# First version of a two-layer max-aggregation graph convolution with residual layer norm, written as five hand-synchronised engine streams in two main passes and a final scatter

A Trainium2 kernel in raw Bass, reviewed for correctness before it was run.

## The reference

~~~python
import numpy as np
import jax
import jax.numpy as jnp
def _softmax(x, axis=-1):
    return jax.nn.softmax(x, axis=axis)
def _gelu(x):
    return jax.nn.gelu(x, approximate=True)
def _silu(x):
    return jax.nn.silu(x)
def _sigmoid(x):
    return jax.nn.sigmoid(x)
def _layernorm(x, axis=-1, eps=1e-05):
    m = jnp.mean(x, axis=axis, keepdims=True)
    v = jnp.var(x, axis=axis, keepdims=True)
    return (x - m) / jnp.sqrt(v + eps)
def _scatter_add(tgt, idx, src, axis=0):
    return tgt.at[idx].add(src)
def _segment_sum(src, seg, n):
    return jax.ops.segment_sum(src, seg, n)
kernel_name = 'mk_gnn_resnorm_d1_gnn_r64_7cd2ed'
def setup_inputs(seed: int=0):
    np.random.seed(seed)
    _w = jnp.asarray
    def _rec_inputs():
        import jax
        import jax.numpy as jnp
        _gk = jax.random.key(seed)
        x = -0.0001006 + 1 * jax.random.normal(jax.random.fold_in(_gk, 1), (100000, 96), jnp.float32)
        src = jax.random.randint(jax.random.fold_in(_gk, 2), (25000,), 0, 100000, jnp.int32)
        dst = jnp.minimum((100000 * jax.random.uniform(jax.random.fold_in(_gk, 3), (25000,)) ** 2.0).astype(jnp.int32), 99999)
        _o = jnp.argsort(dst, stable=True)
        src = src[_o]
        dst = dst[_o]
        edge_attr_32 = 0.000196303 + 1.00016 * jax.random.normal(jax.random.fold_in(_gk, 11), (25000, 32), jnp.float32)
        return (x, src, dst, edge_attr_32)
    x, src, dst, edge_attr_32 = _rec_inputs()
    def _L0_gnn_setup():
        import jax, jax.numpy as jnp
        import numpy as np
        N, E = (50000, 12500)
        DIN = DOUT = 96
        DE = 32
        def _egnn_conv(x, src, dst, edge_attr, W_msg, W_edge, W_root, b):
            msg = x[src] @ W_msg + edge_attr @ W_edge
            agg = jax.ops.segment_max(msg, dst, num_segments=x.shape[0])
            agg = jnp.where(jnp.isneginf(agg), 0.0, agg)
            return agg + x @ W_root + b
        key = jax.random.key(seed)
        ks = jax.random.split(key, 10)
        rn = lambda k, sh, sc: jax.random.normal(k, sh, jnp.float32) * sc
        return {'X': rn(ks[0], (N, DIN), 1.0), 'edge_index': jax.random.randint(ks[1], (2, E), 0, N, jnp.int32), 'edge_attr': rn(ks[2], (E, DE), 1.0), 'W1_msg': rn(ks[3], (DIN, DOUT), DIN ** (-0.5)), 'W1_edge': rn(ks[4], (DE, DOUT), DE ** (-0.5)), 'W1_root': rn(ks[5], (DIN, DOUT), DIN ** (-0.5)), 'b1': jnp.zeros((DOUT,), jnp.float32), 'W2_msg': rn(ks[6], (DOUT, DOUT), DOUT ** (-0.5)), 'W2_edge': rn(ks[7], (DE, DOUT), DE ** (-0.5)), 'W2_root': rn(ks[8], (DOUT, DOUT), DOUT ** (-0.5)), 'b2': jnp.zeros((DOUT,), jnp.float32)}
    _L0_gnn_all = _L0_gnn_setup()
    _L0_gnn_in = {k: v for k, v in _L0_gnn_all.items() if k in ('W1_msg', 'W1_edge', 'W1_root', 'b1', 'W2_msg', 'W2_edge', 'W2_root', 'b2')}
    del _L0_gnn_all
    return {'x': x, 'src': src, 'dst': dst, 'edge_attr_32': edge_attr_32, 'L0_gnn_W1_msg': _L0_gnn_in['W1_msg'], 'L0_gnn_W1_edge': _L0_gnn_in['W1_edge'], 'L0_gnn_W1_root': _L0_gnn_in['W1_root'], 'L0_gnn_b1': _L0_gnn_in['b1'], 'L0_gnn_W2_msg': _L0_gnn_in['W2_msg'], 'L0_gnn_W2_edge': _L0_gnn_in['W2_edge'], 'L0_gnn_W2_root': _L0_gnn_in['W2_root'], 'L0_gnn_b2': _L0_gnn_in['b2']}
def reference(x, src, dst, edge_attr_32, L0_gnn_W1_msg, L0_gnn_W1_edge, L0_gnn_W1_root, L0_gnn_b1, L0_gnn_W2_msg, L0_gnn_W2_edge, L0_gnn_W2_root, L0_gnn_b2):
    import jax
    import jax.numpy as jnp
    def _L0_gnn_ref(X, edge_index, edge_attr, W1_msg, W1_edge, W1_root, b1, W2_msg, W2_edge, W2_root, b2):
        import jax, jax.numpy as jnp
        import numpy as np
        N, E = (50000, 12500)
        DIN = DOUT = 96
        DE = 32
        def _egnn_conv(x, src, dst, edge_attr, W_msg, W_edge, W_root, b):
            msg = x[src] @ W_msg + edge_attr @ W_edge
            agg = jax.ops.segment_max(msg, dst, num_segments=x.shape[0])
            agg = jnp.where(jnp.isneginf(agg), 0.0, agg)
            return agg + x @ W_root + b
        src, dst = (edge_index[0], edge_index[1])
        c1 = jax.nn.leaky_relu(_egnn_conv(X, src, dst, edge_attr, W1_msg, W1_edge, W1_root, b1))
        c2 = jax.nn.leaky_relu(_egnn_conv(c1, src, dst, edge_attr, W2_msg, W2_edge, W2_root, b2))
        return c2
    edge_index = jnp.stack([src, dst])
    x = _layernorm(x + _L0_gnn_ref(x, edge_index, edge_attr_32, L0_gnn_W1_msg, L0_gnn_W1_edge, L0_gnn_W1_root, L0_gnn_b1, L0_gnn_W2_msg, L0_gnn_W2_edge, L0_gnn_W2_root, L0_gnn_b2), axis=-1)
    return x
_drawn_inputs = setup_inputs
def setup_inputs(seed=0):
    import zlib
    import numpy as np
    out = dict(_drawn_inputs(seed))
    spreads = {'L0_gnn_b1': (0.0, 0.1), 'L0_gnn_b2': (0.0, 0.1)}
    factors = {}
    for name, (base, spread) in spreads.items():
        noise = np.random.default_rng([zlib.crc32(name.encode()), seed]).standard_normal(out[name].shape)
        drawn = base * np.exp(spread * noise) if base else spread * noise
        out[name] = jnp.asarray(drawn.astype(out[name].dtype))
    for name, factor in factors.items():
        out[name] = (out[name] * factor).astype(out[name].dtype)
    return out
~~~

## The kernel

A first version; none has passed the check yet.

The kernel computes every node densely as if it had no incoming edge. In the same slots it processes sorted edges in 49 groups of 512, using a segmented max scan, a bucketed matmul search for each source's last incoming edge, and DRAM tables that carry first-layer results into the second layer. The rows of nodes that do have incoming edges are normalised separately and scattered over the dense output at the end. Each engine runs its own program, with peeled first and last slots, double buffers chosen by parity, and counting semaphores, so that dense and edge work overlap.

~~~python
from contextlib import ExitStack
import concourse.bass as bass
from concourse import mybir
N, E, D, DE = 100000, 25000, 96, 32
P = 128
Q = 4
GE = P * Q
G = -(-E // GE)
EP = G * GE
R = 8
CN = P * R
C = -(-(N + 1) // CN)
NP = C * CN
HR = R // 2
HN = CN // 2
BK = EP // P
FLT_MAX = 3.4028234663852886e38
SLOPE = 0.01
EPS = 1e-5
assert C == 2 * G and G % 2 == 1 and HN == GE and EP > E
ALU = mybir.AluOpType
ACT = mybir.ActivationFunctionType
F32 = mybir.dt.float32
I32 = mybir.dt.int32
class Step:
    def __init__(self, k, o):
        self.n = k * 2 + o
        self.par = o % 2
        self.turn = k + o // 2
    def past(self, d):
        return not isinstance(self.n, int) or self.n > d
def build(nc, xrows, xcols, ea_t, src_q, dst_q, dst_next_q, src_flat, dst_b, dst_prev_b, dst_shift_b,
          w1_msg, w1_edge, w1_root, b1, w2_msg, w2_edge, w2_root, b2, out):
    with ExitStack() as ctx:
        def sb(name, shape, dt=F32):
            return ctx.enter_context(nc.sbuf_tensor(name, shape, dt))
        def sem(name):
            return ctx.enter_context(nc.semaphore(name))
        def sem2(name):
            return [sem(name + "0"), sem(name + "1")]
        table1 = nc.dram_tensor("table1", [EP + 1, D], F32).ap()
        same_run = nc.dram_tensor("same_run", [EP], F32).ap()
        root_src = nc.dram_tensor("root_src", [G, D, GE], F32).ap()
        h1_dst = nc.dram_tensor("h1_dst", [G, D, GE], F32).ap()
        wm = [sb("wm1", [P, D]), sb("wm2", [P, D])]
        wr1 = sb("wr1", [D, D])
        wr2 = sb("wr2", [D + 1, D])
        b1c = sb("b1c", [D, 1])
        ident = sb("ident", [P, P])
        epsc = sb("epsc", [P, 1])
        zrow = sb("zrow", [1, D])
        srci = sb("srci", [P, G * Q], I32)
        dsti = sb("dsti", [P, G * Q], I32)
        dstn = sb("dstn", [P, G * Q], I32)
        srcf = sb("srcf", [P, G * Q])
        nsrcf = sb("nsrcf", [P, G * Q])
        outf = sb("outf", [P, G * Q])
        outi = sb("outi", [P, G * Q], I32)
        aggi = sb("aggi", [P, G * Q], I32)
        n_le = sb("n_le", [P, G * Q])
        n_sg = sb("n_sg", [P, G * Q])
        n_bk = sb("n_bk", [P, G * Q])
        dstb = sb("dstb", [P, BK], I32)
        dstp = sb("dstp", [P, BK], I32)
        dsts = sb("dsts", [P, BK], I32)
        pivot = sb("pivot", [P, 1])
        steps = sb("steps", [P, BK + 1])
        runs = sb("runs", [P, BK])
        idx_s = sb("idx_s", [P, 2, Q], I32)
        idx_d = sb("idx_d", [P, 2, Q], I32)
        idx_o = sb("idx_o", [P, 2, Q], I32)
        junk_v = sb("junk_v", [P, BK])
        junk_a = sb("junk_a", [P, BK])
        XT = sb("XT", [D, 2, CN])
        H1 = sb("H1", [D + 1, 2, HN])
        C2 = sb("C2", [P, 2, HR, D])
        Y = sb("Y", [P, 2, R, D])
        ST = sb("ST", [P, R, 6])
        MV = sb("MV", [P, 2, R, 2])
        SD = sb("SD", [P, 2, R])
        RS = sb("RS", [P, R])
        XG = sb("XG", [P, 2, Q, D])
        XD = sb("XD", [P, 2, Q, D])
        XS = sb("XS", [P, 2, GE])
        XDT = sb("XDT", [D, 2, GE])
        SB = sb("SB", [P, 2, GE], I32)
        GEQ = sb("GEQ", [P, 2, GE])
        RUN = sb("RUN", [D, 2, GE])
        SC = sb("SC", [D, 2, GE])
        RT = sb("RT", [D, 2, GE])
        HD = sb("HD", [D + 1, 2, GE])
        ROW = sb("ROW", [P, 2, Q, D])
        CE = sb("CE", [P, 2, Q, D])
        YE = sb("YE", [P, G * Q, D])
        STE = sb("STE", [P, Q, 6])
        MVE = sb("MVE", [P, 2, Q, 2])
        SDE = sb("SDE", [P, 2, Q])
        RSE = sb("RSE", [P, Q])
        OUTR = sb("OUTR", [P, 2, Q, D])
        def ps(name):
            return ctx.enter_context(nc.psum_tensor(name, [P, 512], F32))
        p_h1, p_c2, p_x = ps("p_h1"), ps("p_c2"), ps("p_x")
        p_src, p_dst, p_msg, p_row, p_look = ps("p_src"), ps("p_dst"), ps("p_msg"), ps("p_row"), ps("p_look")
        def turned(t):
            return t.rearrange("m (q p) -> m p q", q=Q)
        def in_order(t):
            return t.rearrange("m (p q) -> m p q", q=Q)
        def rows4(t):
            return t[:, 0:Q * D].rearrange("p (q f) -> p q f", q=Q)
        weights_in = sem("weights_in")
        index_in = sem("index_in")
        buckets_in = sem("buckets_in")
        xt_in = sem2("xt_in")
        ea_in = sem2("ea_in")
        run_in = sem2("run_in")
        srcs_in = sem2("srcs_in")
        root_in = sem2("root_in")
        hd_in = sem2("hd_in")
        xg_in = sem2("xg_in")
        xd_in = sem2("xd_in")
        runs_out = sem("runs_out")
        zero_out = sem("zero_out")
        row_out = sem2("row_out")
        root_out = sem2("root_out")
        hd_out = sem2("hd_out")
        y_out = sem2("y_out")
        xd_kept = sem2("xd_kept")
        staged = sem2("staged")
        scattered = sem2("scattered")
        const_set = sem("const_set")
        ident_set = sem("ident_set")
        prep = sem("prep")
        runs_set = sem("runs_set")
        look_set = sem("look_set")
        src_set = sem("src_set")
        outi_set = sem("outi_set")
        aggi_set = sem("aggi_set")
        idx_copied = sem("idx_copied")
        h1_mm = sem("h1_mm")
        h1_act = sem("h1_act")
        h1_leaky = sem("h1_leaky")
        x_turned = sem("x_turned")
        c2_mm = sem("c2_mm")
        c2_act = sem("c2_act")
        c2_leaky = sem("c2_leaky")
        y_sum = sem("y_sum")
        stats = sem("stats")
        mean_var = sem("mean_var")
        std = sem("std")
        rstd = sem("rstd")
        y_ready = sem("y_ready")
        src_turned = sem("src_turned")
        dst_turned = sem("dst_turned")
        xs_ready = sem("xs_ready")
        xdt_ready = sem("xdt_ready")
        msg_mm = sem("msg_mm")
        root_mm = sem("root_mm")
        rootd_mm = sem("rootd_mm")
        root_act = sem("root_act")
        geq_ready = sem("geq_ready")
        looked = sem("looked")
        le_counted = sem("le_counted")
        sg_counted = sem("sg_counted")
        scanned = sem("scanned")
        hd_sum = sem("hd_sum")
        hd_ready = sem("hd_ready")
        row_turned = sem("row_turned")
        row_ready = sem("row_ready")
        agg_sum = sem("agg_sum")
        c2e_mm = sem("c2e_mm")
        c2e_act = sem("c2e_act")
        c2e_leaky = sem("c2e_leaky")
        ye_sum = sem("ye_sum")
        stats_e = sem("stats_e")
        mean_var_e = sem("mean_var_e")
        std_e = sem("std_e")
        rstd_e = sem("rstd_e")
        ye_ready = sem("ye_ready")
        block = ctx.enter_context(nc.Block())
        def all_groups(eng, slot, first=0):
            slot(0, 0)
            slot(0, 1)
            with eng.Fori(1, G // 2) as k:
                slot(k, 0)
                slot(k, 1)
            slot(G // 2, 0)
        @block.sync
        def _(sp):
            sp.dma_start(srci[:], src_q).then_inc(index_in, 16)
            sp.dma_start(dsti[:], dst_q).then_inc(index_in, 16)
            sp.dma_start(dstn[:], dst_next_q).then_inc(index_in, 16)
            sp.dma_start(dstb[:], dst_b).then_inc(buckets_in, 16)
            sp.dma_start(dstp[:], dst_prev_b).then_inc(buckets_in, 16)
            sp.dma_start(dsts[:], dst_shift_b).then_inc(buckets_in, 16)
            sp.dma_start(wm[0][0:D, :], w1_msg).then_inc(weights_in, 16)
            sp.dma_start(wm[0][D:P, :], w1_edge).then_inc(weights_in, 16)
            sp.dma_start(wm[1][0:D, :], w2_msg).then_inc(weights_in, 16)
            sp.dma_start(wm[1][D:P, :], w2_edge).then_inc(weights_in, 16)
            sp.dma_start(wr1[:], w1_root).then_inc(weights_in, 16)
            sp.dma_start(wr2[0:D, :], w2_root).then_inc(weights_in, 16)
            sp.dma_start(wr2[D:D + 1, :], b2).then_inc(weights_in, 16)
            sp.dma_start(b1c[:], b1).then_inc(weights_in, 16)
            sp.wait_ge(const_set, 1)
            sp.dma_start(table1[EP:EP + 1, :], zrow[:]).then_inc(zero_out, 16)
            sp.wait_ge(runs_set, 1)
            sp.dma_start(same_run.rearrange("(b j) -> b j", b=P), runs[:]).then_inc(runs_out, 16)
            sp.wait_ge(runs_out, 16)
            def load_dense(c):
                if c.past(1):
                    sp.wait_ge(x_turned, c.n * 2 - 2)
                sp.dma_start(XT[:, c.par, :], xcols[:, bass.ds(c.n * CN, CN)]).then_inc(xt_in[c.par], 16)
            def load_edges(s, g):
                if s.past(1):
                    sp.wait_ge(msg_mm, s.n - 1)
                sp.dma_start(XS[D:P, s.par, :], ea_t[:, bass.ds(g.n * GE, GE)]).then_inc(ea_in[s.par], 16)
                if s.past(1):
                    sp.wait_ge(scanned, s.n - 1)
                sp.dma_start(RUN[:, s.par, :], same_run[bass.ds(g.n * GE, GE)].partition_broadcast(D))\
                  .then_inc(run_in[s.par], 16)
            def store_dense(c):
                sp.wait_ge(y_ready, c.n + 1)
                sp.dma_start(out[bass.ds(c.n * CN, CN), :].rearrange("(p r) f -> p (r f)", p=P),
                             Y[:, c.par, :, :].rearrange("p r f -> p (r f)")).then_inc(y_out[c.par], 16)
            def store_a(g):
                sp.wait_ge(xd_in[g.par], (g.turn + 1) * 16 * Q)
                sp.dma_start(YE[:, bass.ds(g.n * Q, Q), :].rearrange("p q f -> p (q f)"),
                             XD[:, g.par, :, :].rearrange("p q f -> p (q f)")).then_inc(xd_kept[g.par], 16)
                sp.wait_ge(root_act, g.n + 1)
                sp.dma_start(root_src[bass.ds(g.n, 1), :, :].rearrange("g d e -> d (g e)"),
                             RT[:, g.par, :]).then_inc(root_out[g.par], 16)
                sp.wait_ge(hd_ready, g.n + 1)
                sp.dma_start(h1_dst[bass.ds(g.n, 1), :, :].rearrange("g d e -> d (g e)"),
                             HD[0:D, g.par, :]).then_inc(hd_out[g.par], 16)
                sp.wait_ge(row_ready, g.n + 1)
                sp.dma_start(table1[bass.ds(g.n * GE, GE), :].rearrange("(p q) f -> p (q f)", p=P),
                             ROW[:, g.par, :, :].rearrange("p q f -> p (q f)")).then_inc(row_out[g.par], 16)
            def slot_a(k, o):
                s = Step(k, o)
                load_dense(s)
                load_edges(s, s)
                if s.past(1):
                    sp.wait_ge(geq_ready, s.n - 1)
                sp.dma_start(SB[:, s.par, :], src_flat[bass.ds(s.n * GE, GE)].partition_broadcast(P))\
                  .then_inc(srcs_in[s.par], 16)
                if s.past(0):
                    before = Step(k, o - 1)
                    store_a(before)
                    if before.past(0):
                        store_dense(Step(k, o - 2))
            all_groups(sp, slot_a)
            last = Step(G // 2, 0)
            store_a(last)
            for par, turns in ((0, G // 2 + 1), (1, G // 2)):
                sp.wait_ge(root_out[par], 16 * turns)
                sp.wait_ge(hd_out[par], 16 * turns)
            def slot_b(k, o):
                s, g = Step(k, o + G), Step(k, o)
                load_dense(s)
                load_edges(s, g)
                if g.past(1):
                    sp.wait_ge(agg_sum, g.n - 1)
                sp.dma_start(RT[:, g.par, :], root_src[bass.ds(g.n, 1), :, :].rearrange("g d e -> d (g e)"))\
                  .then_inc(root_in[g.par], 16)
                if g.past(1):
                    sp.wait_ge(c2e_mm, g.n - 1)
                sp.dma_start(HD[0:D, g.par, :], h1_dst[bass.ds(g.n, 1), :, :].rearrange("g d e -> d (g e)"))\
                  .then_inc(hd_in[g.par], 16)
                store_dense(Step(k, o + G - 2))
            all_groups(sp, slot_b)
            store_dense(Step(G - 1, 0))
            store_dense(Step(G - 1, 1))
            def slot_c(k, o):
                g = Step(k, o)
                sp.wait_ge(ye_ready, g.n + 1)
                if g.past(1):
                    sp.wait_ge(scattered[g.par], g.turn * 16 * Q)
                sp.dma_start(OUTR[:, g.par, :, :].rearrange("p q f -> p (q f)"),
                             YE[:, bass.ds(g.n * Q, Q), :].rearrange("p q f -> p (q f)")).then_inc(staged[g.par], 16)
            all_groups(sp, slot_c)
            for par in (0, 1):
                sp.wait_ge(y_out[par], 16 * G)
        @block.gpsimd
        def _(pool):
            tick_pool = pool.alloc_register("tick_pool")
            pool.reg_mov(tick_pool, 0)
            pool.memset(zrow[:], 0.0).then_inc(const_set, 1)
            pool.memset(epsc[:], EPS).then_inc(ident_set, 1)
            pool.memset(ident[:], 0.0).then_inc(ident_set, 1)
            pool.wait_ge(ident_set, 2)
            pool.affine_select(out=ident[:], in_=ident[:], compare_op=ALU.not_equal, fill=1.0, base=0,
                               pattern=[[-1, P]], channel_multiplier=1).then_inc(ident_set, 1)
            pool.wait_ge(index_in, 48)
            def gather(to, rows, idx, par, bound, done):
                for q in range(Q):
                    pool.indirect_dma_start(
                        out=to[:, par, q, :], out_offset=None, in_=rows,
                        in_offset=bass.IndirectOffsetOnAxis(ap=idx[:, par, q:q + 1], axis=0),
                        bounds_check=bound, oob_is_err=False).then_inc(done[par], 16)
            def slot_a(k, o):
                g = Step(k, o)
                if g.past(1):
                    pool.wait_ge(xg_in[g.par], g.turn * 16 * Q)
                    pool.wait_ge(xd_in[g.par], g.turn * 16 * Q)
                pool.tensor_copy(idx_s[:, g.par, :], srci[:, bass.ds(g.n * Q, Q)]).then_inc(idx_copied, 1)
                pool.tensor_copy(idx_d[:, g.par, :], dsti[:, bass.ds(g.n * Q, Q)]).then_inc(idx_copied, 1)
                if g.past(1):
                    pool.wait_ge(src_turned, g.n - 1)
                pool.wait_ge(idx_copied, g.n * 2 + 2)
                pool.reg_add(tick_pool, tick_pool, 1)
                gather(XG, xrows, idx_s, g.par, NP - 1, xg_in)
                if g.past(1):
                    pool.wait_ge(xd_kept[g.par], g.turn * 16)
                    pool.wait_ge(dst_turned, g.n - 1)
                pool.reg_add(tick_pool, tick_pool, 1)
                gather(XD, xrows, idx_d, g.par, NP - 1, xd_in)
            all_groups(pool, slot_a)
            for par, turns in ((0, G // 2 + 1), (1, G // 2)):
                pool.wait_ge(row_out[par], 16 * turns)
            pool.wait_ge(zero_out, 16)
            pool.wait_ge(aggi_set, 1)
            def slot_b(k, o):
                s, g = Step(k, o + G), Step(k, o)
                pool.wait_ge(xg_in[s.par], s.turn * 16 * Q)
                pool.tensor_copy(idx_s[:, s.par, :], aggi[:, bass.ds(g.n * Q, Q)]).then_inc(idx_copied, 1)
                pool.wait_ge(idx_copied, g.n + 2 * G + 1)
                pool.wait_ge(src_turned, s.n - 1)
                pool.reg_add(tick_pool, tick_pool, 1)
                gather(XG, table1, idx_s, s.par, EP, xg_in)
            all_groups(pool, slot_b)
            for par in (0, 1):
                pool.wait_ge(y_out[par], 16 * G)
            pool.wait_ge(outi_set, 1)
            def slot_c(k, o):
                g = Step(k, o)
                if g.past(1):
                    pool.wait_ge(scattered[g.par], g.turn * 16 * Q)
                pool.tensor_copy(idx_o[:, g.par, :], outi[:, bass.ds(g.n * Q, Q)]).then_inc(idx_copied, 1)
                pool.wait_ge(idx_copied, g.n + 3 * G + 1)
                pool.wait_ge(staged[g.par], (g.turn + 1) * 16)
                pool.reg_add(tick_pool, tick_pool, 1)
                for q in range(Q):
                    pool.indirect_dma_start(
                        out=out, out_offset=bass.IndirectOffsetOnAxis(ap=idx_o[:, g.par, q:q + 1], axis=0),
                        in_=OUTR[:, g.par, q, :], in_offset=None,
                        bounds_check=NP - 1, oob_is_err=False).then_inc(scattered[g.par], 16)
            all_groups(pool, slot_c)
            for par, turns in ((0, G // 2 + 1), (1, G // 2)):
                pool.wait_ge(scattered[par], 16 * Q * turns)
        @block.tensor
        def _(pe):
            pe.wait_ge(weights_in, 128)
            pe.wait_ge(ident_set, 3)
            def h1_half(c, h):
                if h == 0:
                    pe.wait_ge(xt_in[c.par], (c.turn + 1) * 16)
                if c.past(0) or h:
                    pe.wait_ge(h1_act, c.n * 2 + h)
                pe.matmul(p_h1[0:D, :], wr1[:], XT[:, c.par, h * HN:(h + 1) * HN], start=True, stop=True)\
                  .then_inc(h1_mm, 1)
            def c2_half(c, h):
                if c.past(0) or h:
                    pe.wait_ge(y_sum, c.n * 2 + h)
                for r in range(HR):
                    last = pe.transpose(p_x[:, r * D:(r + 1) * D],
                                        XT[:, c.par, h * HN + r * P:h * HN + (r + 1) * P], ident[0:D, 0:D])
                last.then_inc(x_turned, 1)
                pe.wait_ge(h1_leaky, c.n * 2 + h + 1)
                if c.past(0) or h:
                    pe.wait_ge(c2_leaky, c.n * 2 + h)
                for r in range(HR):
                    last = pe.matmul(p_c2[:, r * D:(r + 1) * D], H1[:, h, r * P:(r + 1) * P], wr2[:],
                                     start=True, stop=True)
                last.then_inc(c2_mm, 1)
            def look_up(g, j):
                if g.past(0) or j:
                    pe.wait_ge(le_counted, g.n * 2 + j)
                    pe.wait_ge(sg_counted, g.n * 2 + j)
                for i in range(2):
                    q = 2 * j + i
                    last = pe.matmul(p_look[:, i * (BK + 1):(i + 1) * (BK + 1)], GEQ[:, g.par, q::Q], steps[:],
                                     start=True, stop=True)
                last.then_inc(looked, 1)
            def turn_group(src, par, to, done):
                for q in range(Q):
                    last = pe.transpose(to[0:D, q * P:(q + 1) * P], src[:, par, q, :], ident[:])
                last.then_inc(done, 1)
            def slot_a(k, o):
                g = Step(k, o)
                pe.wait_ge(xg_in[g.par], (g.turn + 1) * 16 * Q)
                if g.past(0):
                    pe.wait_ge(root_act, g.n)
                turn_group(XG, g.par, p_src, src_turned)
                pe.wait_ge(xd_in[g.par], (g.turn + 1) * 16 * Q)
                if g.past(0):
                    pe.wait_ge(hd_sum, g.n)
                turn_group(XD, g.par, p_dst, dst_turned)
                h1_half(g, 0)
                pe.wait_ge(geq_ready, g.n + 1)
                pe.wait_ge(look_set, 1)
                look_up(g, 0)
                pe.wait_ge(xs_ready, g.n + 1)
                pe.wait_ge(ea_in[g.par], (g.turn + 1) * 16)
                if g.past(0):
                    pe.wait_ge(scanned, g.n)
                pe.matmul(p_msg[0:D, :], wm[0][:], XS[:, g.par, :], start=True, stop=True).then_inc(msg_mm, 1)
                pe.matmul(p_src[0:D, :], wr1[:], XS[0:D, g.par, :], start=True, stop=True).then_inc(root_mm, 1)
                pe.wait_ge(xdt_ready, g.n + 1)
                pe.matmul(p_dst[0:D, :], wr1[:], XDT[:, g.par, :], start=True, stop=True).then_inc(rootd_mm, 1)
                c2_half(g, 0)
                h1_half(g, 1)
                look_up(g, 1)
                pe.wait_ge(scanned, g.n + 1)
                if g.past(0):
                    pe.wait_ge(row_ready, g.n)
                for q in range(Q):
                    last = pe.transpose(p_row[:, q * D:(q + 1) * D], SC[:, g.par, q::Q], ident[0:D, 0:D])
                last.then_inc(row_turned, 1)
                c2_half(g, 1)
            all_groups(pe, slot_a)
            pe.wait_ge(root_act, G)
            pe.wait_ge(row_ready, G)
            def slot_b(k, o):
                s, g = Step(k, o + G), Step(k, o)
                pe.wait_ge(xg_in[s.par], (s.turn + 1) * 16 * Q)
                if g.past(0):
                    pe.wait_ge(agg_sum, g.n)
                turn_group(XG, s.par, p_src, src_turned)
                h1_half(s, 0)
                c2_half(s, 0)
                pe.wait_ge(xs_ready, s.n + 1)
                pe.wait_ge(ea_in[s.par], (s.turn + 1) * 16)
                pe.wait_ge(scanned, s.n)
                pe.matmul(p_msg[0:D, :], wm[1][:], XS[:, s.par, :], start=True, stop=True).then_inc(msg_mm, 1)
                h1_half(s, 1)
                c2_half(s, 1)
                pe.wait_ge(scanned, s.n + 1)
                pe.wait_ge(hd_in[g.par], (g.turn + 1) * 16)
                if g.past(0):
                    pe.wait_ge(c2e_leaky, g.n)
                for q in range(Q):
                    to = p_row[:, q * D:(q + 1) * D]
                    pe.matmul(to, HD[:, g.par, q * P:(q + 1) * P], wr2[:], start=True, stop=False)
                    last = pe.matmul(to, SC[:, s.par, q::Q], ident[0:D, 0:D], start=False, stop=True)
                last.then_inc(c2e_mm, 1)
            all_groups(pe, slot_b)
        @block.scalar
        def _(act):
            act.wait_ge(weights_in, 128)
            act.wait_ge(ident_set, 3)
            act.wait_ge(src_set, 1)
            def h1_half(c, h):
                act.wait_ge(h1_mm, c.n * 2 + h + 1)
                if c.past(0):
                    act.wait_ge(c2_mm, c.n * 2 + h - 1)
                act.activation(H1[0:D, h, :], p_h1[0:D, :], ACT.Identity, bias=b1c[:]).then_inc(h1_act, 1)
            def c2_half(c, h):
                act.wait_ge(c2_mm, c.n * 2 + h + 1)
                if c.past(0):
                    act.wait_ge(y_sum, c.n * 2 + h - 1)
                act.activation(C2[:, h, :, :], rows4(p_c2), ACT.Copy, scale=SLOPE).then_inc(c2_act, 1)
            def std_of(c):
                act.wait_ge(mean_var, c.n + 1)
                if c.past(1):
                    act.wait_ge(rstd, c.n - 1)
                act.activation(SD[:, c.par, :], MV[:, c.par, :, 1], ACT.Sqrt, bias=epsc[:]).then_inc(std, 1)
            def signs(g, j):
                act.wait_ge(looked, g.n * 2 + j + 1)
                for i in range(2):
                    t = g.n * Q + 2 * j + i
                    last = act.activation(junk_a[:], p_look[:, i * (BK + 1):i * (BK + 1) + BK], ACT.Sign,
                                          bias=nsrcf[:, bass.ds(t, 1)], accum_out=n_sg[:, bass.ds(t, 1)])
                last.then_inc(sg_counted, 1)
            def slot_a(k, o):
                g = Step(k, o)
                act.wait_ge(src_turned, g.n + 1)
                if g.past(1):
                    act.wait_ge(root_mm, g.n - 1)
                act.activation(in_order(XS[0:D, g.par, :]), turned(p_src[0:D, :]), ACT.Copy).then_inc(xs_ready, 1)
                act.wait_ge(dst_turned, g.n + 1)
                if g.past(1):
                    act.wait_ge(rootd_mm, g.n - 1)
                act.activation(XDT[:, g.par, :], p_dst[0:D, :], ACT.Copy).then_inc(xdt_ready, 1)
                h1_half(g, 0)
                if g.past(0):
                    std_of(Step(k, o - 1))
                signs(g, 0)
                act.wait_ge(root_mm, g.n + 1)
                if g.past(1):
                    act.wait_ge(root_out[g.par], g.turn * 16)
                act.activation(RT[:, g.par, :], p_src[0:D, :], ACT.Identity, bias=b1c[:]).then_inc(root_act, 1)
                c2_half(g, 0)
                h1_half(g, 1)
                signs(g, 1)
                act.wait_ge(row_turned, g.n + 1)
                if g.past(1):
                    act.wait_ge(row_out[g.par], g.turn * 16)
                act.activation(ROW[:, g.par, :, :], rows4(p_row), ACT.Copy).then_inc(row_ready, 1)
                c2_half(g, 1)
            all_groups(act, slot_a)
            def std_e_of(g):
                act.wait_ge(mean_var_e, g.n + 1)
                if g.past(1):
                    act.wait_ge(rstd_e, g.n - 1)
                act.activation(SDE[:, g.par, :], MVE[:, g.par, :, 1], ACT.Sqrt, bias=epsc[:]).then_inc(std_e, 1)
            def slot_b(k, o):
                s, g = Step(k, o + G), Step(k, o)
                h1_half(s, 0)
                std_of(Step(k, o + G - 1))
                if g.past(0):
                    std_e_of(Step(k, o - 1))
                c2_half(s, 0)
                h1_half(s, 1)
                c2_half(s, 1)
                act.wait_ge(c2e_mm, g.n + 1)
                if g.past(1):
                    act.wait_ge(ye_sum, g.n - 1)
                act.activation(CE[:, g.par, :, :], rows4(p_row), ACT.Copy, scale=SLOPE).then_inc(c2e_act, 1)
            all_groups(act, slot_b)
            std_of(Step(G - 1, 1))
            std_e_of(Step(G // 2, 0))
        @block.vector
        def _(dve):
            tick_dve = dve.alloc_register("tick_dve")
            dve.reg_mov(tick_dve, 0)
            chained = [0]
            def chain(ins):
                chained[0] += 1
                ins.then_inc(prep, 1)
                dve.wait_ge(prep, chained[0])
            dve.wait_ge(buckets_in, 48)
            chain(dve.tensor_tensor(runs[:], dstb[:], dstp[:], ALU.is_equal))
            chain(dve.tensor_scalar(runs[:], runs[:], 2.0, -1.0, ALU.mult, ALU.add))
            dve.tensor_scalar(runs[:], runs[:], FLT_MAX, None, ALU.mult).then_inc(runs_set, 1)
            dve.wait_ge(index_in, 48)
            dve.tensor_copy(srcf[:], srci[:])
            dve.tensor_scalar(nsrcf[:], srci[:], -1.0, None, ALU.mult).then_inc(src_set, 1)
            chain(dve.tensor_copy(pivot[:], dstb[:, 0:1]))
            chain(dve.memset(pivot[0:1, :], -1.0))
            chain(dve.tensor_tensor(steps[:, 0:BK], dstb[:], dsts[:], ALU.subtract))
            chain(dve.memset(steps[:, BK:BK + 1], float(BK)))
            dve.memset(steps[0:1, BK:BK + 1], 0.0).then_inc(look_set, 1)
            chain(dve.tensor_tensor(outf[:], dsti[:], dstn[:], ALU.is_equal))
            dve.scalar_tensor_tensor(out=outi[:], in0=outf[:], scalar=float(1 << 20), in1=dsti[:],
                                     op0=ALU.mult, op1=ALU.add).then_inc(outi_set, 1)
            dve.memset(H1[D:D + 1, :, :], 1.0)
            chain(dve.memset(HD[D:D + 1, :, :], 1.0))
            def leaky(t):
                return dve.scalar_tensor_tensor(out=t, in0=t, scalar=SLOPE, in1=t, op0=ALU.mult, op1=ALU.max)
            def h1_half(c, h):
                dve.wait_ge(h1_act, c.n * 2 + h + 1)
                leaky(H1[0:D, h, :]).then_inc(h1_leaky, 1)
            def c2_half(c, h):
                dve.wait_ge(c2_act, c.n * 2 + h + 1)
                dve.tensor_tensor(C2[:, h, :, :], rows4(p_c2), C2[:, h, :, :], ALU.max).then_inc(c2_leaky, 1)
            def y_half(c, h):
                dve.wait_ge(c2_leaky, c.n * 2 + h + 1)
                dve.wait_ge(x_turned, c.n * 2 + h + 1)
                if h == 0 and c.past(1):
                    dve.wait_ge(y_out[c.par], c.turn * 16)
                dve.tensor_tensor(Y[:, c.par, h * HR:(h + 1) * HR, :], rows4(p_x), C2[:, h, :, :], ALU.add)\
                   .then_inc(y_sum, 1)
            def stats_of(c):
                if c.past(0):
                    dve.wait_ge(mean_var, c.n)
                dve.wait_ge(y_sum, c.n * 2 + 2)
                dve.reg_add(tick_dve, tick_dve, 1)
                for r in range(R):
                    last = dve.bn_stats(ST[:, r, :], Y[:, c.par, r, :])
                last.then_inc(stats, 1)
                dve.wait_ge(stats, c.n + 1)
                dve.reg_add(tick_dve, tick_dve, 1)
                for r in range(R):
                    last = dve.bn_aggr(MV[:, c.par, r, :], ST[:, r, :])
                last.then_inc(mean_var, 1)
            def normalise(c):
                dve.wait_ge(std, c.n + 1)
                dve.reciprocal(RS[:], SD[:, c.par, :]).then_inc(rstd, 1)
                dve.wait_ge(rstd, c.n + 1)
                for r in range(R):
                    y = Y[:, c.par, r, :]
                    last = dve.tensor_scalar(y, y, MV[:, c.par, r, 0:1], RS[:, r:r + 1], ALU.subtract, ALU.mult)
                last.then_inc(y_ready, 1)
            def counts(g, j):
                dve.wait_ge(looked, g.n * 2 + j + 1)
                for i in range(2):
                    t = g.n * Q + 2 * j + i
                    at = i * (BK + 1)
                    dve.tensor_scalar(junk_v[:], p_look[:, at:at + BK], srcf[:, bass.ds(t, 1)], 0.0, ALU.is_le,
                                      ALU.add, accum_out=n_le[:, bass.ds(t, 1)])
                    last = dve.tensor_copy(n_bk[:, bass.ds(t, 1)], p_look[:, at + BK:at + BK + 1])
                last.then_inc(le_counted, 1)
            def scan(s, first):
                dve.wait_ge(msg_mm, s.n + 1)
                dve.wait_ge(run_in[s.par], (s.turn + 1) * 16)
                start = -FLT_MAX if first else SC[:, 1 - s.par, GE - 1:GE]
                if s.past(0):
                    dve.wait_ge(scanned, s.n)
                dve.tensor_tensor_scan(SC[:, s.par, :], RUN[:, s.par, :], p_msg[0:D, :], start, ALU.min, ALU.max)\
                   .then_inc(scanned, 1)
            def slot_a(k, o):
                g = Step(k, o)
                dve.wait_ge(srcs_in[g.par], (g.turn + 1) * 16)
                if g.past(1):
                    dve.wait_ge(looked, g.n * 2 - 2)
                dve.tensor_scalar(GEQ[:, g.par, :], SB[:, g.par, :], pivot[:], None, ALU.is_ge)\
                   .then_inc(geq_ready, 1)
                h1_half(g, 0)
                counts(g, 0)
                if g.past(1):
                    dve.wait_ge(row_turned, g.n - 1)
                scan(g, isinstance(g.n, int) and g.n == 0)
                c2_half(g, 0)
                y_half(g, 0)
                dve.wait_ge(rootd_mm, g.n + 1)
                dve.wait_ge(scanned, g.n + 1)
                if g.past(1):
                    dve.wait_ge(hd_out[g.par], g.turn * 16)
                dve.scalar_tensor_tensor(
                    out=HD[0:D, g.par, :].rearrange("m (q p) -> m q p", q=Q),
                    in0=p_dst[0:D, :].rearrange("m (q p) -> m q p", q=Q), scalar=b1c[:],
                    in1=SC[:, g.par, :].rearrange("m (p q) -> m q p", q=Q),
                    op0=ALU.add, op1=ALU.add).then_inc(hd_sum, 1)
                h1_half(g, 1)
                counts(g, 1)
                dve.wait_ge(hd_sum, g.n + 1)
                leaky(HD[0:D, g.par, :]).then_inc(hd_ready, 1)
                c2_half(g, 1)
                if g.past(0):
                    normalise(Step(k, o - 1))
                y_half(g, 1)
                stats_of(g)
            all_groups(dve, slot_a)
            dve.wait_ge(sg_counted, 2 * G)
            dve.wait_ge(le_counted, 2 * G)
            found, last = outf, srcf
            chain(dve.scalar_tensor_tensor(out=found[:], in0=n_le[:], scalar=2.0, in1=n_sg[:], op0=ALU.mult, op1=ALU.add))
            chain(dve.tensor_scalar(found[:], found[:], float(BK), None, ALU.is_gt))
            chain(dve.tensor_tensor(last[:], n_le[:], n_bk[:], ALU.add))
            chain(dve.tensor_scalar(last[:], last[:], float(-1 - EP), None, ALU.add))
            chain(dve.tensor_tensor(last[:], last[:], found[:], ALU.mult))
            dve.tensor_scalar(aggi[:], last[:], float(EP), None, ALU.add).then_inc(aggi_set, 1)
            for par, turns in ((0, G // 2 + 1), (1, G // 2)):
                dve.wait_ge(xd_kept[par], 16 * turns)
            dve.wait_ge(root_mm, G)
            dve.wait_ge(row_turned, G)
            def ye(g):
                return YE[:, bass.ds(g.n * Q, Q), :]
            def normalise_e(g):
                dve.wait_ge(std_e, g.n + 1)
                dve.reciprocal(RSE[:], SDE[:, g.par, :]).then_inc(rstd_e, 1)
                dve.wait_ge(rstd_e, g.n + 1)
                for q in range(Q):
                    y = YE[:, bass.ds(g.n * Q + q, 1), :]
                    last = dve.tensor_scalar(y, y, MVE[:, g.par, q, 0:1], RSE[:, q:q + 1], ALU.subtract, ALU.mult)
                last.then_inc(ye_ready, 1)
            def leaky_e(g):
                dve.wait_ge(c2e_act, g.n + 1)
                dve.tensor_tensor(CE[:, g.par, :, :], rows4(p_row), CE[:, g.par, :, :], ALU.max)\
                   .then_inc(c2e_leaky, 1)
            def sum_e(g):
                dve.wait_ge(c2e_leaky, g.n + 1)
                dve.tensor_tensor(ye(g), ye(g), CE[:, g.par, :, :], ALU.add).then_inc(ye_sum, 1)
                if g.past(0):
                    dve.wait_ge(mean_var_e, g.n)
                dve.wait_ge(ye_sum, g.n + 1)
                dve.reg_add(tick_dve, tick_dve, 1)
                for q in range(Q):
                    last = dve.bn_stats(STE[:, q, :], YE[:, bass.ds(g.n * Q + q, 1), :])
                last.then_inc(stats_e, 1)
                dve.wait_ge(stats_e, g.n + 1)
                dve.reg_add(tick_dve, tick_dve, 1)
                for q in range(Q):
                    last = dve.bn_aggr(MVE[:, g.par, q, :], STE[:, q, :])
                last.then_inc(mean_var_e, 1)
            def slot_b(k, o):
                s, g = Step(k, o + G), Step(k, o)
                dve.wait_ge(src_turned, s.n + 1)
                dve.wait_ge(root_in[g.par], (g.turn + 1) * 16)
                dve.wait_ge(msg_mm, s.n - 1)
                dve.tensor_tensor(in_order(XS[0:D, s.par, :]), turned(p_src[0:D, :]), in_order(RT[:, g.par, :]),
                                  ALU.add).then_inc(agg_sum, 1)
                h1_half(s, 0)
                dve.wait_ge(agg_sum, g.n + 1)
                leaky(XS[0:D, s.par, :]).then_inc(xs_ready, 1)
                c2_half(s, 0)
                if g.past(1):
                    normalise_e(Step(k, o - 2))
                y_half(s, 0)
                h1_half(s, 1)
                if g.past(1):
                    dve.wait_ge(c2e_mm, g.n - 1)
                scan(s, isinstance(g.n, int) and g.n == 0)
                c2_half(s, 1)
                normalise(Step(k, o + G - 1))
                y_half(s, 1)
                if g.past(0):
                    leaky_e(Step(k, o - 1))
                stats_of(s)
                if g.past(0):
                    sum_e(Step(k, o - 1))
            all_groups(dve, slot_b)
            normalise(Step(G - 1, 1))
            normalise_e(Step(G // 2 - 1, 1))
            leaky_e(Step(G // 2, 0))
            sum_e(Step(G // 2, 0))
            normalise_e(Step(G // 2, 0))
def kernel(x, src, dst, edge_attr_32, L0_gnn_W1_msg, L0_gnn_W1_edge, L0_gnn_W1_root, L0_gnn_b1,
           L0_gnn_W2_msg, L0_gnn_W2_edge, L0_gnn_W2_root, L0_gnn_b2):
    import numpy as np
    import concourse.bacc as bacc
    from concourse.bass_utils import run_bass_kernel_spmd as run
    x, src, dst, ea = (np.asarray(a) for a in (x, src, dst, edge_attr_32))
    xrows = np.zeros((NP, D), x.dtype)
    xrows[:N] = x
    xcols = xrows.reshape(C, P, 2, HR, D).transpose(4, 0, 2, 3, 1).reshape(D, NP)
    ea_t = np.zeros((DE, EP), ea.dtype)
    ea_t[:, :E] = ea.T
    src_p = np.zeros(EP, src.dtype)
    src_p[:E] = src
    dst_p = np.full(EP + 1, N, dst.dtype)
    dst_p[:E] = dst
    dst_p[EP] = N + 1
    before = np.concatenate([np.full(1, -1, dst.dtype), dst_p[:EP - 1]])
    def by_group(a):
        return a.reshape(G, P, Q).transpose(1, 0, 2).reshape(P, G * Q)
    buckets = dst_p[:EP].reshape(P, BK)
    shifted = np.concatenate([np.zeros((1, BK), dst.dtype), buckets[:-1]])
    arrays = {
        "xrows": xrows, "xcols": xcols, "ea_t": ea_t,
        "src_q": by_group(src_p), "dst_q": by_group(dst_p[:EP]), "dst_next_q": by_group(dst_p[1:]),
        "src_flat": src_p, "dst_b": buckets, "dst_prev_b": before.reshape(P, BK), "dst_shift_b": shifted,
        "w1_msg": L0_gnn_W1_msg, "w1_edge": L0_gnn_W1_edge, "w1_root": L0_gnn_W1_root,
        "b1": np.asarray(L0_gnn_b1).reshape(D, 1),
        "w2_msg": L0_gnn_W2_msg, "w2_edge": L0_gnn_W2_edge, "w2_root": L0_gnn_W2_root,
        "b2": np.asarray(L0_gnn_b2).reshape(1, D),
    }
    nc = bacc.Bacc("TRN2", target_bir_lowering=False, num_devices=1)
    sent, args = {}, []
    for name, a in arrays.items():
        a = np.ascontiguousarray(a)
        sent[f"in_{name}"] = a
        args.append(nc.dram_tensor(f"in_{name}", a.shape, mybir.dt.from_np(a.dtype), kind="ExternalInput").ap())
    out = nc.dram_tensor("out_rows", (NP, D), F32, kind="ExternalOutput").ap()
    build(nc, *args, out)
    r = run(nc, [sent], core_ids=[0])
    return r.results[0]["out_rows"][:N]
~~~

## The check

The check is the build for the chip, then a run in the instruction-level simulator with its race detector on. The run must end, and the outputs must be finite and agree with the reference within bounds. The ways it can end:

A. it passes
B. a data race: two accesses to the same memory (SBUF, PSUM or DRAM) that nothing orders, a PSUM bank conflict among them
C. a semaphore race: a wait that different increments can meet, or an increment or clear that is not ordered with a wait and can change what the wait sees
D. deadlock or hang: instructions wait on each other for ever, whether the build finds the cycle, the simulator stops, or the run times out
E. NaN or inf turns up in an output or on the way
F. wrong values: finite, but they differ from the reference by more than the check allows
G. a read of memory that was never written or still holds another tile's data, or an access out of bounds
H. the build refuses the kernel: no space, an operand or instruction that the hardware rules do not allow, or a check of the builder such as low-precision accumulation
I. the chip stops the program with an error

## The review, before the run

**Sizes.** G=49, C=98, EP=25088, BK=196. `all_groups` runs 2+46+1=49 slots. SBUF use is roughly 165 KB per partition, mostly `YE` at 75 KB. All eight PSUM banks are used, and about 84 semaphores. `p_look` holds 2×197=394 fp32 columns, under 512.

**Layouts and numerics.**
- `xcols` and the store of `Y` agree: row p*8+h*4+r maps to column h*512+r*128+p.
- The scan resets on `-FLT_MAX` and carries `SC[:, 1 - s.par, GE-1:GE]` across groups.
- The search telescopes integers below 2^24, so it is exact. `2*n_le + n_sg` equals BK plus the number of equal entries, so `found` is right.
- A missing source reads the zero row EP. Edges that do not end a run get index 2^20+dst and fail the bounds check. No NaN source was found.

**First pass.**
- `p_src` is guarded by `root_act` and `xs_ready`. `p_dst` is guarded by `hd_sum` and `xdt_ready`.
- `XT` reuse waits `x_turned >= 2n-2`. `Y` reuse waits `y_out`. `RT`, `HD` and `ROW` wait on their store semaphores.
- Gather semaphores step by 64 per turn, and the next turn waits for the previous total.
- `b1c` reaches VectorE transitively through `rootd_mm`.
- Walking the five streams through slot g finds no cycle. `std_of` of chunk g-1 needs `stats_of`, which closed VectorE's previous slot.

**PSUM sharing.** `signs` on ScalarE and `counts` on VectorE both read `p_look` after `looked`, and nothing orders the two reads. The Trainium skill's PSUM page says that reads by two engines in one bank and quadrant also collide. If the race detector counts read against read, this is reported in group 0. The back-to-back writes of `junk_a` and `junk_v` stay on one in-order engine each.

**Second pass.** The parity shift is right: s=49+g, and the first slot has par 1, turn 24, with 24 earlier loads. `xs_ready` changes its incrementing engine from ScalarE to VectorE, and this is ordered through `root_act >= G`. `SC`, `XS` and `p_row` reuse are guarded.

The place that deserves the least trust is the edge-side standard deviation on ScalarE. ScalarE's `slot_b` runs in this order:
- `h1_half(s, 0)` and `std_of(...)`;
- `std_e_of(Step(k, o - 1))`, whose first line is `act.wait_ge(mean_var_e, g.n + 1)`;
- `c2_half(s, 0)`, which increments `c2_act`.

VectorE's `slot_b` meets `c2_half(s, 0)` early, with `dve.wait_ge(c2_act, c.n * 2 + h + 1)`. It calls `sum_e(Step(k, o - 1))`, the only source of `mean_var_e`, as the very last step of the same slot.

Slot (0,1) of this pass has g=1 and s=50:
- ScalarE calls `std_e_of` for group 0 and waits for `mean_var_e >= 1`.
- Slot 0 ran no `sum_e`, because `g.past(0)` was false, so the count is 0.
- VectorE waits in `c2_half` for `c2_act >= 101`. After chunks 0 to 49 the count is 100.
- Increment 101 lies behind ScalarE's wait. The `mean_var_e` increment lies behind VectorE's wait.

Both streams are in order, so neither moves. TensorE then stops on results that never come, SP stops on `y_ready`, and GpSimd stops on later `src_turned` or `y_out` values. The tail calls make the totals balance, so only the position is wrong. VectorE consumes `std_e` two slots late through `normalise_e(Step(k, o - 2))`, so it did not need the value so early. The cycle depends on no timing.

**What could fail earlier.** The build could refuse `bn_stats` on the three-dimensional `YE[:, bass.ds(...,1), :]` view, or dynamic accumulator outputs. The detector could report the `p_look` reads. Concurrent scatters touch distinct rows and are issued only after the hang.

Chances: A 2%, B 17%, C 2%, D 67%, E 1%, F 2%, G 1%, H 7%, I 1%.

Forecast: D

## The result

The version failed with a data race.

~~~text
RaceCondition: Single-core race (core 0)
WRITE(junk_v) without proper synchronization with prior op WRITE(junk_v) which is DVE instruction #17, but this WRITE is only synchronized with DVE instructions through #15.
Prior Instruction I-1940 : DVE TensorScalarPtr wait:S[looked]>=1 out=[dt.float32@junk_v_set:[[196, 128], [1, 196]], dt.float32@n_le_set:[[196, 128], [1, 1]]] in=[dt.float32@p_look_set:[[512, 128], [1, 196]], dt.float32@srcf_set:[[196, 128], [1, 1]], 0] op0=AluOpType.is_le reverse0=False op1=AluOpType.add reverse1=False apply_transpose=False is_tensor_scalar_addr=False is_scalar_tensor_tensor=False is_tensor_tensor_scan=False negate_second_output=False 
Current Instruction I-1942 : DVE TensorScalarPtr out=[dt.float32@junk_v_set:[[196, 128], [1, 196]], dt.float32@n_le_set+1:[[196, 128], [1, 1]]] in=[dt.float32@p_look_set+197:[[512, 128], [1, 196]], dt.float32@srcf_set+1:[[196, 128], [1, 1]], 0] op0=AluOpType.is_le reverse0=False op1=AluOpType.add reverse1=False apply_transpose=False is_tensor_scalar_addr=False is_scalar_tensor_tensor=False is_tensor_tensor_scan=False negate_second_output=False 
~~~

## The repair

A later version passed the same check. Against the failing version:

~~~diff
--- before.py
+++ after.py
@@ -27,8 +27,9 @@
         self.n = k * 2 + o
         self.par = o % 2
         self.turn = k + o // 2
+        self.least = o + 2 * (k if isinstance(k, int) else 1)
     def past(self, d):
-        return not isinstance(self.n, int) or self.n > d
+        return self.least > d
 def build(nc, xrows, xcols, ea_t, src_q, dst_q, dst_next_q, src_flat, dst_b, dst_prev_b, dst_shift_b,
           w1_msg, w1_edge, w1_root, b1, w2_msg, w2_edge, w2_root, b2, out):
     with ExitStack() as ctx:
@@ -69,8 +70,8 @@
         idx_s = sb("idx_s", [P, 2, Q], I32)
         idx_d = sb("idx_d", [P, 2, Q], I32)
         idx_o = sb("idx_o", [P, 2, Q], I32)
-        junk_v = sb("junk_v", [P, BK])
-        junk_a = sb("junk_a", [P, BK])
+        junk_v = sb("junk_v", [P, 2, BK])
+        junk_a = sb("junk_a", [P, 2, BK])
         XT = sb("XT", [D, 2, CN])
         H1 = sb("H1", [D + 1, 2, HN])
         C2 = sb("C2", [P, 2, HR, D])
@@ -467,7 +468,7 @@
                 act.wait_ge(looked, g.n * 2 + j + 1)
                 for i in range(2):
                     t = g.n * Q + 2 * j + i
-                    last = act.activation(junk_a[:], p_look[:, i * (BK + 1):i * (BK + 1) + BK], ACT.Sign,
+                    last = act.activation(junk_a[:, i, :], p_look[:, i * (BK + 1):i * (BK + 1) + BK], ACT.Sign,
                                           bias=nsrcf[:, bass.ds(t, 1)], accum_out=n_sg[:, bass.ds(t, 1)])
                 last.then_inc(sg_counted, 1)
             def slot_a(k, o):
@@ -506,8 +507,8 @@
                 s, g = Step(k, o + G), Step(k, o)
                 h1_half(s, 0)
                 std_of(Step(k, o + G - 1))
-                if g.past(0):
-                    std_e_of(Step(k, o - 1))
+                if g.past(1):
+                    std_e_of(Step(k, o - 2))
                 c2_half(s, 0)
                 h1_half(s, 1)
                 c2_half(s, 1)
@@ -517,6 +518,7 @@
                 act.activation(CE[:, g.par, :, :], rows4(p_row), ACT.Copy, scale=SLOPE).then_inc(c2e_act, 1)
             all_groups(act, slot_b)
             std_of(Step(G - 1, 1))
+            std_e_of(Step(G // 2 - 1, 1))
             std_e_of(Step(G // 2, 0))
         @block.vector
         def _(dve):
@@ -582,10 +584,11 @@
                 last.then_inc(y_ready, 1)
             def counts(g, j):
                 dve.wait_ge(looked, g.n * 2 + j + 1)
+                dve.wait_ge(sg_counted, g.n * 2 + j + 1)
                 for i in range(2):
                     t = g.n * Q + 2 * j + i
                     at = i * (BK + 1)
-                    dve.tensor_scalar(junk_v[:], p_look[:, at:at + BK], srcf[:, bass.ds(t, 1)], 0.0, ALU.is_le,
+                    dve.tensor_scalar(junk_v[:, i, :], p_look[:, at:at + BK], srcf[:, bass.ds(t, 1)], 0.0, ALU.is_le,
                                       ALU.add, accum_out=n_le[:, bass.ds(t, 1)])
                     last = dve.tensor_copy(n_bk[:, bass.ds(t, 1)], p_look[:, at + BK:at + BK + 1])
                 last.then_inc(le_counted, 1)
~~~

## Which parts matter

Each of these was run through the same check:

- only the part of the repair at lines 72 to 73 (from `junk_v = sb("junk_v", [P, BK])`) of the failing version: was refused by the build ("AssertionError: activation free size mismatch: AP[0] has 392 elements per partition, AP[1] has 196 elements per partition /   line 499, in _: all_groups(act, slot_a) /   line 181, in all_groups: slot(0, 0)")
- only the part of the repair at lines 470 to 470 (from `last = act.activation(junk_a[:], p_look[:, i * (BK + 1):i * (BK + 1) +`) of the failing version: was refused by the build ("IndexError: too many indices for AP: access pattern is 2-dimensional, but 3 were indexed /   line 499, in _: all_groups(act, slot_a) /   line 181, in all_groups: slot(0, 0)")
- only the part of the repair at lines 585 to 588 (from `for i in range(2):`) of the failing version: was refused by the build ("IndexError: too many indices for AP: access pattern is 2-dimensional, but 3 were indexed /   line 633, in _: all_groups(dve, slot_a) /   line 181, in all_groups: slot(0, 0)")
- the repair without its part at lines 72 to 73 (from `junk_v = sb("junk_v", [P, BK])`) of the failing version: was refused by the build ("IndexError: too many indices for AP: access pattern is 2-dimensional, but 3 were indexed /   line 500, in _: all_groups(act, slot_a) /   line 182, in all_groups: slot(0, 0)")
- the repair without its part at lines 470 to 470 (from `last = act.activation(junk_a[:], p_look[:, i * (BK + 1):i * (BK + 1) +`) of the failing version: was refused by the build ("AssertionError: activation free size mismatch: AP[0] has 392 elements per partition, AP[1] has 196 elements per partition /   line 500, in _: all_groups(act, slot_a) /   line 182, in all_groups: slot(0, 0)")
- the repair without its part at lines 509 to 510 (from `if g.past(0):`) of the failing version: deadlocked ("DeadlockException: Deadlock detected! / simulate(): machine quiescent with 15 timeline(s) still parked — deadlock: /   core 0 I-1299: parked on DeviceAcquire { device: Engine { engine: PE, component: WAIT_STAGE }, role: OTHER, parts: DeviceParts { mask: 65535, mode: 0 } }")

## Why

**The fault.** Both trips of the loop in `counts` write the same scratch tile, and no semaphore separates them:

- `dve.tensor_scalar(junk_v[:], p_look[:, at:at + BK], ...)` with i=0, the prior instruction I-1940;
- `last = dve.tensor_copy(n_bk[:, bass.ds(t, 1)], ...)`;
- the same `tensor_scalar` with i=1, the current instruction I-1942.

The operands place the pair: I-1940 writes `n_le_set` at column 0, and I-1942 writes `n_le_set+1` and reads `srcf_set+1`. So t is 0 and then 1, which is `counts(g, 0)` of group 0.

**The numbers in the message.** Counting the data instructions of the vector block from 1:

- #1 to #3 build `runs`, and #4 and #5 build `srcf` and `nsrcf`.
- #6 to #10 build `pivot` and `steps`, and #11 and #12 build `outf` and `outi`.
- #13 and #14 are the memsets of `H1` and `HD`.
- #15 writes `GEQ` with `.then_inc(geq_ready, 1)`.
- #16 is `leaky` on `H1`.
- #17 is the first write of `junk_v`, #18 the copy, #19 the second write.

The wait `dve.wait_ge(looked, g.n * 2 + j + 1)` is met by TensorE's `look_up(g, 0)`. TensorE issues that after `pe.wait_ge(geq_ready, g.n + 1)`, so it proves completion through #15. TensorE waits for `h1_leaky` only later, in `c2_half`, so #16 is not covered. Nothing after #17 raises the bound before #19. Program order alone does not satisfy the detector.

**What removes it.** `junk_v = sb("junk_v", [P, 2, BK])` together with `junk_v[:, i, :]` gives each trip its own half. The next use of a half, in lookup j=1, is ordered by lines already present. `counts` waits for `looked`, and `look_up` first waits for `le_counted`, which the last copy of the earlier `counts` raises. This is a cure: the two unordered writes no longer share bytes.

`junk_a` has the same shape on ScalarE: two `activation` calls in `signs` write it with no wait between. Its split removes the same hazard. That the old `junk_a` would be reported is not run.

**What the runs of parts decide.** The declaration alone, either indexing change alone (the one in `counts` together with its added wait), and the repair lacking the declaration or the `junk_a` indexing were all refused by the build for shape reasons. They show only that declaration and uses must change together. No run shows the split alone.

By reading, no other part can order #17 before #19. The added `dve.wait_ge(sg_counted, ...)` stands before the loop, so it cannot cover #17. It puts the two engines' reads of the `p_look` bank in sequence, a separate matter.

**A second fault.** The repair without its change at lines 509 to 510 deadlocked. In `slot_b`, ScalarE calls `std_e_of(Step(k, o - 1))` before `c2_half(s, 0)`. VectorE's `c2_half(s, 0)` comes before `sum_e(Step(k, o - 1))`.

In slot (0, 1), ScalarE waits for `mean_var_e >= 1`, which VectorE's later `sum_e` raises. VectorE waits for `c2_act >= 101`, which ScalarE's later `c2_half` raises; only 100 have come. Delaying `std_e_of` by one group, with the added tail call, breaks this cycle. It has nothing to do with the race, which is met in the first pass.

The `least` change to `past` accompanies the delay. `Step(k, o - 2)` can now be group 0 in the loop's first trip, where the old test would have emitted a wait for -1. That consequence is not run.

**Not settled.** The runs do not show whether the `p_look` reads would be reported. The printed deadlock text names a parked TensorE timeline, not the ScalarE and VectorE pair.

## On a chip

The race on `junk_v` should do no harm to the result on a chip, because the code never reads that tile: only `n_le`, at distinct columns, is used. This rests on the code. The Trainium skill's VectorE page shows stale same-engine reads after writes but gives no measurement for two writes, and the deadlock in the second pass is a separate fault. So are the unordered `p_look` reads by ScalarE and VectorE, which by the Trainium skill's PSUM page collide on a chip if they overlap in time and can return wrong data.

## The review in hindsight

The step that went wrong is "The back-to-back writes of `junk_a` and `junk_v` stay on one in-order engine each." The review found the exact pair and then closed it by assuming that order of issue is enough.

The code argues against that assumption. `chain` waits on `prep` after each VectorE instruction passed to it. `scan` has `dve.wait_ge(scanned, s.n)` after the previous scan, and `hd_sum` is waited for before `leaky(HD...)`. VectorE waits on its own semaphores at many other same-engine overlaps, so the missing wait between the two trips of `counts` stood out. Asking which VectorE instruction `looked >= 1` proves complete gives the `GEQ` write, two instructions short of the first `junk_v` write.

The one candidate the review named for B was the `p_look` reads, a different pair.

The deadlock worked out for `std_e_of` is real: the repair without that change deadlocked, and the arithmetic of 100 against 101 holds. It lies in the second pass, however. The race is met in group 0 of the first pass, so the letter D missed what fails first.

## What to carry to other kernels

With hand-placed semaphores, do not close a same-engine overlap on VectorE or ScalarE by saying that the engine is in order: the detector here refused two consecutive writes to a scratch tile that nothing reads. For each repeated write to the same bytes there, find the wait or explicit drain that proves the earlier write complete, and count which instruction it covers. Throwaway outputs beside an `accum_out` need the same check as real data. When two faults are found, place both in execution order before deciding which shows first.
